# A change to a kernel

A Trainium2 kernel in raw Bass. Each change is traced through the code before it is run; then its result is given, and at the end why.

## The inputs

From the reference program:

~~~python
kernel_name = 'mk_xattn_ffn_d1_seqx_r4_da0f9e'
~~~

The reference program's inputs, by name, type and shape:

~~~text
x: float32 [2, 1024, 256]
ctx_1024: float32 [2, 77, 256]
mask_BxSxS2_ik0: int32 [2, 1024, 77]
L0_xattn_Wq: float32 [256, 256]
L0_xattn_bq: float32 [256]
L0_xattn_Wk: float32 [256, 256]
L0_xattn_bk: float32 [256]
L0_xattn_Wv: float32 [256, 256]
L0_xattn_bv: float32 [256]
L0_xattn_Wo: float32 [256, 256]
L0_xattn_bo: float32 [256]
L0_ffn_ln1_g: float32 [256]
L0_ffn_ln1_b: float32 [256]
L0_ffn_attn_w: float32 [256, 256]
L0_ffn_ln2_g: float32 [256]
L0_ffn_ln2_b: float32 [256]
L0_ffn_gate_w: float32 [8, 256]
L0_ffn_gate_proj: float32 [8, 1024, 256]
L0_ffn_up_proj: float32 [8, 1024, 256]
L0_ffn_down_proj: float32 [8, 256, 1024]
~~~

## The kernel

This version passes the check below. Parts that the changes do not touch are left out, as marked.

~~~python
from contextlib import ExitStack, nullcontext
import concourse.bass as bass
from concourse import mybir
F32 = mybir.dt.float32
F32R = mybir.dt.float32r
I32 = mybir.dt.int32
U32 = mybir.dt.uint32
ALU = mybir.AluOpType
ACT = mybir.ActivationFunctionType
AX_X = mybir.AxisListType.X
P = 128
BATCH, SEQ, D, KEYS = 2, 1024, 256, 77
HEADS, HD = 16, 16
KD = D // P
TOKENS = BATCH * SEQ
TILES = TOKENS // P
HALF_HEADS = HEADS // KD
BANK_HEADS = 512 // KEYS
SCORES = HEADS * KEYS
FULL_BANKS = HEADS // BANK_HEADS
FULL_HEADS = FULL_BANKS * BANK_HEADS
RANKS_AT = (HEADS - FULL_HEADS) * KEYS
CHUNKS = -(-SCORES // P)
LOGITS_AT = HEADS * (HD + 1)
VW = HD + 1
EXPERTS, INTER, TOPK = 8, 1024, 2
IC = INTER // P
FULL_BLOCKS = TOKENS * TOPK // P
BLOCKS = FULL_BLOCKS + EXPERTS - 1
SPARE = EXPERTS - 1
LIST_ROWS = EXPERTS * TOKENS + SPARE * P
LIST_COLS = LIST_ROWS // P
WCOLS = KD * 2 * INTER + IC * D
GU_COLS = KD * 2 * INTER
SPLIT = 2 * WCOLS
GATHERS = 4
PARTS = KD + 1
EPS = 1e-5
NEG = -1e9
SCALE = 1.0 / HD ** 0.5
def chunk_heads(c):
    width = min(P, SCORES - c * P)
    first = c * P // KEYS
    return first, (c * P + width - 1) // KEYS - first + 1
PT_ROUNDS = -(-CHUNKS // 4)
SMALL, CONSTS = 3, 9
CHUNK_SLOTS = max(chunk_heads(c)[1] for c in range(CHUNKS))
class Step(tuple):
    def __new__(cls, n, r, unroll):
        step = super().__new__(cls, (n, r))
        step.unroll = unroll
        return step
    @property
    def par(self):
        return self[1] % 2
def back(it, lag):
    d = it[1] - lag
    return Step(it[0] + d // it.unroll, d % it.unroll, it.unroll)
def number(step):
    return step.unroll * step[0] + step[1]
LN1, XT, QK, PV, PROJ, LN2, MIX, LIST, SCATTER = range(9)
def within(tile, count):
    t = number(tile)
    return not isinstance(t, int) or 0 <= t < count
def wait_count(eng, sem, count):
    if not isinstance(count, int) or count > 0:
        eng.wait_ge(sem, count)
def wait_apart(eng, sem, count, met):
    eng.wait_ge(sem, count)
    eng.sem_inc(met, 1)
def pipeline(eng, body, count, lag, first, unroll=2, begin=0, end=None):
    rounds = ((end or count) - first) // unroll
    for i in range(begin, first):
        body(Step(i // unroll, i % unroll, unroll))
    with eng.Fori(first // unroll, first // unroll + rounds) as n:
        for r in range(unroll):
            body(Step(n, r, unroll))
    for i in range(first + unroll * rounds, count + lag):
        body(Step(i // unroll, i % unroll, unroll))
def xattn_moe(nc, x, ctx, mask, wqT, wkT, wvT, woT, awT, gwT, columns, bv, bo, experts, out):
    with ExitStack() as stack:
        def sb(name, shape, dt=F32):
            return stack.enter_context(nc.sbuf_tensor(name, shape, dt))
        def sem(name):
            return stack.enter_context(nc.semaphore(name))
        z2_rows = nc.dram_tensor("z2_rows", (TOKENS + P, D), F32).ap()
        acc_rows = nc.dram_tensor("acc_rows", (TOKENS + P, D), F32).ap()
        lists = nc.dram_tensor("lists", (LIST_ROWS, 2), I32).ap()
        psum = stack.enter_context(nc.psum_tensor("psum", [P, 8, 512], F32))
        bank = [psum[:, i, :] for i in range(8)]
        ident = sb("ident", [P, P])
# ... lines 92 to 94 left out
        head_of = sb("head_of", [P, HALF_HEADS])
        row_i = sb("row_i", [P, HALF_HEADS], I32)
        row_f = sb("row_f", [P, HALF_HEADS])
        gw_sb = sb("gw", [P, KD, EXPERTS])
        vecs = sb("vecs", [P, 6, KD])
        bq_c, bk_c, g1_c, b1_c, g2_c, b2_c = range(6)
        bv_sb = sb("bv", [P, D])
        bo_sb = sb("bo", [P, D])
# ... lines 103 to 115 left out
        expert_f = sb("expert_f", [P, EXPERTS])
        list_base = sb("list_base", [P, EXPERTS])
# ... lines 118 to 122 left out
        before = sb("before", [P, 2, EXPERTS])
# ... lines 124 to 127 left out
        expert_i = sb("expert_i", [P, EXPERTS], I32)
# ... lines 129 to 132 left out
        fill = sb("fill", [P, LIST_COLS, 2], I32)
        zeros = sb("zeros", [P, D])
        J = BLOCKS + 1
        steps_i = sb("steps_i", [1, J], I32)
        steps = sb("steps", [1, J])
        upto = sb("upto", [1, EXPERTS, EXPERTS])
        cnt = sb("cnt", [1, EXPERTS])
        over = sb("over", [1, EXPERTS, TILES])
# ... lines 141 to 148 left out
        first = sb("first", [1, J])
# ... lines 150 to 157 left out
        w_raw = sb("w_raw", [P, 2 * WCOLS])
# ... lines 159 to 167 left out
        def tile_sb(name, shape):
            return tiles_only.enter_context(nc.sbuf_tensor(name, shape, F32))
        x1_sb = tile_sb("x1_sb", [P, TILES, D])
        x_sb = tile_sb("x_sb", [P, TILES, D])
        k_diag = tile_sb("k_diag", [P, BATCH, KD, HALF_HEADS, KEYS])
        ceil_f = tile_sb("ceil_f", [P, TILES, KEYS])
        mask_i = ceil_f[:, :, :].bitcast(I32)
        s_sb = tile_sb("s_sb", [P, 2, SCORES])
        p_sb = tile_sb("p_sb", [P, 2, SCORES])
        pT = tile_sb("pT", [P, 2, CHUNKS, P])
        v_heads = tile_sb("v_heads", [P, BATCH, HEADS, VW])
        v_chunks = tile_sb("v_chunks", [P, CHUNKS, BATCH, CHUNK_SLOTS, VW])
        ctx_sb = tile_sb("ctx_sb", [P, BATCH, D])
        ctxT = tile_sb("ctxT", [P, KD, BATCH, KEYS])
        wq_sb, wk_sb, wv_sb, wo_sb, aw_sb = (tile_sb(n, [P, KD, D]) for n in ("wq", "wk", "wv", "wo", "aw"))
# ... lines 183 to 190 left out
        x_in = [sem(f"x_in{i}") for i in range(4)]
        ctx_in, mask_in, small_in, wkv_in, wqo_in, aw_in = (
            sem(n) for n in ("ctx_in", "mask_in", "small_in", "wkv_in", "wqo_in", "aw_in"))
        w_in = [sem(f"w_in{i}") for i in range(2)]
        raw_ready = sem("raw_ready")
        w_ready = sem("w_ready")
        dn_hi, gu_hi = sem("dn_hi"), [sem(f"gu_hi{k}") for k in range(KD)]
        consts = sem("consts")
        sel_step, head_step = sem("sel_step"), sem("head_step")
        ctxT_ps, ctxT_done, k_ps, v_ps, k_done, v_done, v_in = (
            sem(n) for n in ("ctxT_ps", "ctxT_done", "k_ps", "v_ps", "k_done", "v_done", "v_in"))
        ceil_step, ceil_done, xb_done = sem("ceil_step"), sem("ceil_done"), sem("xb_done")
        st = [sem(f"st{i}") for i in range(4)]
        var = [sem(f"var{i}") for i in range(4)]
# ... lines 205 to 218 left out
        pad_out, fill_done, fill_out = sem("pad_out"), sem("fill_done"), sem("fill_out")
# ... lines 220 to 224 left out
        iota_done, router_const = sem("iota_done"), sem("router_const")
# ... lines 226 to 241 left out
        def of(tensor, tile):
            return tensor[:, number(tile)]
        def weights(buffer, slot, width, at, cols):
            return buffer[:, bass.ds(slot * width + at, cols)]
        def present(eng, b):
            if not isinstance(number(b), int) or number(b) < FULL_BLOCKS:
                return nullcontext()
            return eng.If(eng.value_load(present_tab[0:1, number(b):number(b) + 1], min_val=0, max_val=1))
# ... lines 250 to 261 left out
        @block.sync
        def _(sp):
            sp.dma_start(ctx_sb[0:KEYS, :, :], ctx.rearrange("b k d -> k b d")).then_inc(ctx_in, 16)
            for w, src in ((wk_sb, wkT), (wv_sb, wvT)):
                sp.dma_start(w[:, :, :], src.rearrange("(k p) n -> p k n", p=P)).then_inc(wkv_in, 16)
            for i in range(4):
                for b in range(BATCH):
                    sp.dma_start(x_sb_pairs[:, 2 * i:2 * i + 2, b, :], x_tiles[:, 2 * i:2 * i + 2, b, :]).then_inc(x_in[i], 16)
            for w, src in ((wq_sb, wqT), (wo_sb, woT)):
                sp.dma_start(w[:, :, :], src.rearrange("(k p) n -> p k n", p=P)).then_inc(wqo_in, 16)
            sp.dma_start(aw_sb[:, :, :], awT.rearrange("(k p) n -> p k n", p=P)).then_inc(aw_in, 16)
            sp.dma_start(gw_sb[:, :, :], gwT.rearrange("(k p) n -> p k n", p=P)).then_inc(aw_in, 16)
            for e in range(2):
                sp.dma_start(w_raw[:, e * WCOLS:(e + 1) * WCOLS], experts[e]).then_inc(w_in[e], 16)
            sp.wait_ge(fill_done, 1)
            sp.dma_start(lists.rearrange("(p c) k -> p c k", p=P), fill[:, :, :]).then_inc(fill_out, 16)
            sp.dma_start(z2_rows[TOKENS:TOKENS + P, :], zeros[:, :]).then_inc(pad_out, 16)
            sp.dma_start(acc_rows[TOKENS:TOKENS + P, :], zeros[:, :]).then_inc(pad_out, 16)
            for e in range(2):
                sp.wait_ge(w_in[e], 16)
                sp.sem_inc(raw_ready, 1)
            def store(t):
                sp.wait_ge(z2_done, number(t) + 1)
                sp.dma_start(z2_tiles[t[0], t[1]], z2[:, t[1], :]).then_inc(z2_out[t[1]], 16)
                sp.wait_ge(acc_done, number(t) + 1)
                sp.dma_start(acc_tiles[t[0], t[1]], of(x_sb, t)).then_inc(acc_out, 16)
            pipeline(sp, store, TILES, 0, 0)
            for e in range(2, EXPERTS):
                sp.wait_ge(w_ready, PARTS * (e - 1))
                sp.dma_start(w_raw[:, e % 2 * WCOLS:(e % 2 + 1) * WCOLS], experts[e]).then_inc(w_in[e % 2], 16)
                sp.wait_ge(w_in[e % 2], 16 * (e // 2 + 1))
                sp.sem_inc(raw_ready, 1)
            every = sp.value_load(added_tab[0:1, 0:1], min_val=16 * FULL_BLOCKS, max_val=16 * BLOCKS)
            sp.wait_ge(added, every)
            for b in range(BATCH):
                sp.dma_start(out_tiles[:, b], acc_tiles[:, b]).then_inc(out_done, 16)
            sp.wait_ge(out_done, 16 * BATCH)
        @block.gpsimd
        def _(pool):
            nc.gpsimd.memset(ident[:, :], 0.0).then_inc(sel_step, 1)
            nc.gpsimd.memset(below[:, :], 0.0).then_inc(sel_step, 1)
            nc.gpsimd.memset(upto[:, :, :], 1.0).then_inc(sel_step, 1)
            nc.gpsimd.memset(ones[:, :], 1.0).then_inc(consts, 1)
            nc.gpsimd.memset(half_neg[:, :], -0.5).then_inc(consts, 1)
            nc.gpsimd.memset(v_heads[:, :, :, HD:VW], 1.0).then_inc(consts, 1)
            nc.gpsimd.memset(v_chunks[:, :, :, :, :], 0.0).then_inc(consts, 1)
            nc.gpsimd.memset(before[:, 0, :], 0.0).then_inc(consts, 1)
            pool.wait_ge(sel_step, 3)
            nc.gpsimd.affine_select(out=ident[:, :], in_=ident[:, :], compare_op=ALU.not_equal, fill=1.0,
                                    base=0, pattern=[[-1, P]], channel_multiplier=1).then_inc(consts, 1)
            nc.gpsimd.affine_select(out=below[:, :], in_=below[:, :], compare_op=ALU.is_ge, fill=1.0,
                                    base=0, pattern=[[-1, P]], channel_multiplier=1).then_inc(consts, 1)
# ... lines 314 to 318 left out
            nc.gpsimd.iota(fill[:, :, 0], pattern=[[1, LIST_COLS]], base=0, channel_multiplier=LIST_COLS).then_inc(iota_done, 1)
            nc.gpsimd.iota(tokens[:, :, :], pattern=[[P, TILES], [0, TOPK]], base=0, channel_multiplier=1).then_inc(iota_done, 1)
            nc.gpsimd.memset(fill[:, :, 1], 0).then_inc(iota_done, 1)
            nc.gpsimd.memset(zeros[:, :], 0.0).then_inc(iota_done, 1)
            pool.wait_ge(small_in, 16 * SMALL)
            for i in range(4):
                pool.wait_ge(x_in[i], 32)
                nc.gpsimd.tensor_tensor(x1_sb[:, 4 * i:4 * i + 4, :], x_sb[:, 4 * i:4 * i + 4, :],
                                        bo_sb[:, :].unsqueeze(1).to_broadcast([P, 4, D]), ALU.add).then_inc(xb_done, 1)
            def inverse_root(norm, t, used=None):
                par = t[1]
                if used is not None:
                    wait_count(pool, used, number(t) - 1)
                wait_apart(pool, var[norm], number(t) + 1, pool_met)
                nc.gpsimd.tensor_scalar(var_eps[norm][:, par:par + 1], mv[norm][:, par, 1:2], EPS, None, ALU.add).then_inc(eps[norm], 1)
                pool.wait_ge(eps[norm], number(t) + 1)
                nc.gpsimd.tensor_tensor(rstd[norm][:, par:par + 1], var_eps[norm][:, par:par + 1], half_neg[:, :], ALU.pow).then_inc(rs[norm], 1)
            pool.wait_ge(fill_out, 16)
            def tiles(it):
                t0, t2, t5, t6, t8 = (back(it, lag) for lag in (LN1, QK, LN2, MIX, SCATTER))
                if within(t5, TILES):
                    inverse_root(1, t5)
                if within(t6, TILES):
                    inverse_root(3, t6)
                if within(t8, TILES):
                    par = t8[1]
                    wait_apart(pool, pair_done, number(t8) + 1, pool_met)
                    for k in range(TOPK):
                        nc.gpsimd.indirect_dma_start(
                            lists, bass.IndirectOffsetOnAxis(ap=pos[:, par, k:k + 1], axis=0),
                            pair[:, par, k, :], None, bounds_check=LIST_ROWS - 1).then_inc(listed[par], 16)
                if within(t5, TILES):
                    inverse_root(2, t5, z_done)
                if within(t6, TILES):
                    pool.wait_ge(h_done, number(t6) + 1)
                    nc.gpsimd.tensor_tensor(of(x_sb, t6), of(x1_sb, t6), h[:, t6[1], :], ALU.add).then_inc(acc_done, 1)
                if within(t0, TILES):
                    inverse_root(0, t0, xn_done)
                if within(t2, TILES):
                    par = t2[1]
                    s3 = s_sb[:, par, :].rearrange("p (h k) -> p h k", h=HEADS)
                    for part, (h0, h1) in enumerate(((0, FULL_HEADS), (FULL_HEADS, HEADS))):
                        pool.wait_ge(max_done, 2 * number(t2) + part + 1)
                        nc.gpsimd.tensor_tensor(s3[:, h0:h1, :], s3[:, h0:h1, :],
                                                s_max[:, par, h0:h1].unsqueeze(2).to_broadcast([P, h1 - h0, KEYS]),
                                                ALU.subtract).then_inc(sub_done, 1)
            pipeline(pool, tiles, TILES, SCATTER, SCATTER)
            def split(slot, expert):
                pool.wait_ge(dn_hi, expert)
                nc.gpsimd.tensor_tensor(weights(split_w, slot, SPLIT, WCOLS + GU_COLS, WCOLS - GU_COLS),
                                        weights(w_raw, slot, WCOLS, GU_COLS, WCOLS - GU_COLS),
                                        weights(split_w, slot, SPLIT, GU_COLS, WCOLS - GU_COLS).bitcast(F32), ALU.subtract).then_inc(w_ready, 1)
# ... lines 371 to 411 left out
        def _(act_e):
            act_e.dma_start(vecs[:, :, :], columns).then_inc(small_in, 16)
            act_e.dma_start(bv_sb[:, :], bv.partition_broadcast(P)).then_inc(small_in, 16)
            act_e.dma_start(bo_sb[:, :], bo.partition_broadcast(P)).then_inc(small_in, 16)
            for b in range(BATCH):
                act_e.dma_start(mask_i.rearrange("p (i b) k -> p i b k", b=2)[:, :, b, :],
                                mask.rearrange("b (i p) k -> p i b k", p=P)[:, :, b, :]).then_inc(mask_in, 16)
            act_e.wait_ge(v_done, 2)
            act_e.wait_ge(consts, CONSTS)
            for c in range(CHUNKS):
                first, n = chunk_heads(c)
                for s in range(first, first + n):
                    k0 = max(0, c * P - s * KEYS)
                    k1 = min(KEYS, (c + 1) * P - s * KEYS)
                    r0 = s * KEYS + k0 - c * P
                    act_e.dma_start(v_chunks[r0:r0 + k1 - k0, c, :, s - first, :],
                                    v_heads[k0:k1, :, s, :]).then_inc(v_in, 16)
            act_e.wait_ge(small_in, 16 * SMALL)
            def tiles(it):
                t0, t1, t2, t3, t4, t5, t6, t7 = (back(it, lag) for lag in (LN1, XT, QK, PV, PROJ, LN2, MIX, LIST))
                def weights_out(r):
                    c0 = 4 * r
                    n = min(4, CHUNKS - c0)
                    act_e.wait_ge(pT_ps, PT_ROUNDS * number(t3) + r + 1)
                    nc.scalar.activation(pT[:, t3[1], c0:c0 + n, :], bank[4 + r % 2][:, 0:n * P], ACT.Copy).then_inc(pT_done, 1)
                def norm_apply(norm, dst, src, t, done):
                    act_e.wait_ge(sh[norm], number(t) + 1)
                    nc.scalar.activation(dst, src, ACT.Identity, bias=shift[norm][:, t[1]:t[1] + 1],
                                         scale=rstd[norm][:, t[1]:t[1] + 1]).then_inc(done, 1)
                if within(t2, TILES):
                    act_e.wait_ge(q_ps, number(t2) + 1)
                    for m in range(KD):
                        nc.scalar.activation(qT[:, t2[1], m, :], bank[6][:, m * P:(m + 1) * P], ACT.Identity,
                                             bias=vecs[:, bq_c, m:m + 1]).then_inc(q_done, 1)
                if within(t3, TILES):
                    weights_out(0)
                    weights_out(1)
                if within(t7, TILES):
                    act_e.wait_ge(gap_done, number(t7) + 1)
                    nc.scalar.activation(e2[:, t7[1], :], gap[:, t7[1], :], ACT.Exp).then_inc(e2_done, 1)
                if within(t4, TILES):
                    act_e.wait_ge(oT_ps, number(t4) + 1)
                    nc.scalar.activation(oT[:, t4[1], :, :], bank[7][:, 0:D], ACT.Copy).then_inc(oT_done, 1)
                if within(t1, TILES):
                    act_e.wait_ge(xnT_ps, number(t1) + 1)
                    nc.scalar.activation(xnT[:, t1[1], :, :], bank[6][:, 0:D], ACT.Copy).then_inc(xnT_done, 1)
                if within(t3, TILES):
                    weights_out(2)
                if within(t6, TILES):
                    act_e.wait_ge(tT_ps, number(t6) + 1)
                    for k in range(KD):
                        nc.scalar.activation(tT[:, t6[1], k, :], bank[3][:, k * P:(k + 1) * P], ACT.Identity,
                                             bias=vecs[:, b2_c, k:k + 1], scale=vecs[:, g2_c, k:k + 1]).then_inc(tT_done, 1)
                if within(t5, TILES):
                    norm_apply(2, z[:, t5[1], :], xf[:, t5[1], :], t5, z_done)
                    act_e.wait_ge(uT_ps, number(t5) + 1)
                    for k in range(KD):
                        nc.scalar.activation(uT[:, t5[1], k, :], bank[5][:, k * P:(k + 1) * P], ACT.Identity,
                                             bias=vecs[:, b1_c, k:k + 1], scale=vecs[:, g1_c, k:k + 1]).then_inc(uT_done, 1)
                if within(t0, TILES):
                    norm_apply(0, xn[:, t0[1], :], of(x_sb, t0), t0, xn_done)
                if within(t2, TILES):
                    for part, (c0, c1) in enumerate(((0, FULL_HEADS * KEYS), (FULL_HEADS * KEYS, SCORES))):
                        act_e.wait_ge(sub_done, 2 * number(t2) + part + 1)
                        nc.scalar.activation(p_sb[:, t2[1], c0:c1], s_sb[:, t2[1], c0:c1], ACT.Exp, scale=SCALE).then_inc(p_done, 1)
            pipeline(act_e, tiles, TILES, LIST, SCATTER)
            def split(slot, expert):
                for k in range(KD):
                    at, cols = k * 2 * INTER, 2 * INTER
                    nc.scalar.activation(weights(split_w, slot, SPLIT, at, cols),
                                         weights(w_raw, slot, WCOLS, at, cols), ACT.Copy).then_inc(gu_hi[k], 1)
# ... lines 483 to 514 left out
            pipeline(act_e, experts_, BLOCKS, 2, 4, GATHERS, end=FULL_BLOCKS)
        @block.vector
        def _(dve):
            dve.wait_ge(ctxT_ps, 1)
            nc.vector.tensor_copy(ctxT[:, :, :, :], bank[0][:, 0:KD * BATCH * KEYS]).then_inc(ctxT_done, 1)
            dve.wait_ge(small_in, 16 * SMALL)
            dve.wait_ge(consts, CONSTS)
            dve.wait_ge(v_ps, 1)
            for b in range(BATCH):
                nc.vector.tensor_tensor(v_heads[0:KEYS, b, :, 0:HD],
                                        bank[2 + b][0:KEYS, 0:D].rearrange("p (h d) -> p h d", h=HEADS),
                                        bv_sb[0:KEYS, :].rearrange("p (h d) -> p h d", h=HEADS), ALU.add).then_inc(v_done, 1)
            nc.vector.tensor_copy(row_f[:, :], row_i[:, :]).then_inc(head_step, 1)
            dve.wait_ge(head_step, 1)
            nc.vector.tensor_scalar(head_of[:, :], row_f[:, :], float(HD), None, ALU.is_lt).then_inc(head_step, 1)
            nc.vector.tensor_scalar(row_f[:, :], row_f[:, :], 0.0, None, ALU.is_ge).then_inc(head_step, 1)
            dve.wait_ge(head_step, 3)
            nc.vector.tensor_tensor(head_of[:, :], head_of[:, :], row_f[:, :], ALU.mult).then_inc(head_step, 1)
            dve.wait_ge(head_step, 4)
            dve.wait_ge(k_ps, 1)
            for m in range(KD):
                for q in range(HALF_HEADS):
                    nc.vector.tensor_scalar(k_diag[:, :, m, q, :],
                                            bank[1][:, m * BATCH * KEYS:(m + 1) * BATCH * KEYS].rearrange("p (b k) -> p b k", b=BATCH),
                                            vecs[:, bk_c, m:m + 1], head_of[:, q:q + 1], ALU.add, ALU.mult).then_inc(k_done, 1)
            dve.wait_ge(mask_in, 32)
            nc.vector.tensor_scalar(ceil_f[:, :, :], mask_i, 0.0, 3e38, ALU.not_equal, ALU.mult).then_inc(ceil_step, 1)
            dve.wait_ge(ceil_step, 1)
            nc.vector.tensor_scalar(ceil_f[:, :, :], ceil_f[:, :, :], NEG / SCALE, None, ALU.add).then_inc(ceil_step, 1)
            dve.wait_ge(ceil_step, 2)
            dve.wait_ge(iota_done, 6)
            nc.vector.tensor_scalar(fill[:, :, 0], fill[:, :, 0], P - 1, TOKENS, ALU.bitwise_and, ALU.bitwise_or).then_inc(fill_done, 1)
            nc.vector.tensor_copy(expert_f[:, :], expert_i[:, :]).then_inc(router_const, 1)
            nc.vector.tensor_copy(steps[:, :], steps_i[:, :]).then_inc(router_const, 1)
            dve.wait_ge(router_const, 2)
            nc.vector.tensor_scalar(list_base[:, :], expert_f[:, :], float(TOKENS), None, ALU.mult).then_inc(router_const, 1)
            for i in range(4):
                dve.wait_ge(x_in[i], 32)
            def norm_stats(norm, src, t):
                nc.vector.bn_stats(stats[:, t[1], :], src).then_inc(st[norm], 1)
            def norm_moments(norm, t):
                wait_apart(dve, st[norm], number(t) + 1, dve_met)
                nc.vector.bn_aggr(mv[norm][:, t[1], :], stats[:, t[1], :]).then_inc(var[norm], 1)
            def norm_shift(norm, t):
                par = t[1]
                dve.wait_ge(rs[norm], number(t) + 1)
                nc.vector.tensor_scalar(shift[norm][:, par:par + 1], mv[norm][:, par, 0:1], rstd[norm][:, par:par + 1], -1.0,
                                        ALU.mult, ALU.mult).then_inc(sh[norm], 1)
            def norm_apply(norm, dst, src, t, done):
                dve.wait_ge(rs[norm], number(t) + 1)
                nc.vector.tensor_scalar(dst, src, mv[norm][:, t[1], 0:1], rstd[norm][:, t[1]:t[1] + 1],
                                        ALU.subtract, ALU.mult).then_inc(done, 1)
            for i in range(4):
                dve.wait_ge(xb_done, i + 1)
            def tiles(it):
                t0, t2, t4, t5, t6, t7 = (back(it, lag) for lag in (LN1, QK, PROJ, LN2, MIX, LIST))
                if within(t5, TILES):
                    dve.wait_ge(wo_ps, number(t5) + 1)
                    nc.vector.tensor_tensor(of(x1_sb, t5), bank[7][:, 0:D], of(x1_sb, t5), ALU.add).then_inc(x1_done, 1)
                if within(t6, TILES):
                    dve.wait_ge(aw_ps, number(t6) + 1)
# ... lines 576 to 626 left out
                if within(t5, TILES):
                    norm_moments(2, t5)
                if within(t0, TILES):
                    norm_stats(0, of(x_sb, t0), t0)
                    norm_moments(0, t0)
                def scores_out(part):
                    s3 = s_sb[:, t2[1], :].rearrange("p (h k) -> p h k", h=HEADS)
                    if part == 0:
                        nc.vector.tensor_tensor(
                            s3[:, 0:FULL_HEADS, :].rearrange("p (g s) k -> p g s k", g=FULL_BANKS),
                            psum[:, 0:FULL_BANKS, 0:BANK_HEADS * KEYS].rearrange("p g (s k) -> p g s k", s=BANK_HEADS),
                            of(ceil_f, t2).unsqueeze(1).unsqueeze(1).to_broadcast([P, FULL_BANKS, BANK_HEADS, KEYS]), ALU.min).then_inc(s_done, 1)
                    else:
                        rest = HEADS - FULL_HEADS
                        nc.vector.tensor_tensor(
                            s3[:, FULL_HEADS:HEADS, :], psum[:, FULL_BANKS, 0:rest * KEYS].rearrange("p (s k) -> p s k", s=rest),
                            of(ceil_f, t2).unsqueeze(1).to_broadcast([P, rest, KEYS]), ALU.min).then_inc(s_done, 1)
                def maxima(part):
                    h0, h1 = ((0, FULL_HEADS), (FULL_HEADS, HEADS))[part]
                    s3 = s_sb[:, t2[1], :].rearrange("p (h k) -> p h k", h=HEADS)
                    dve.wait_ge(s_done, 2 * number(t2) + part + 1)
                    nc.vector.reduce_max(s_max[:, t2[1], h0:h1], s3[:, h0:h1, :], AX_X).then_inc(max_done, 1)
# ... lines 649 to 671 left out
                if within(t7, TILES):
# ... lines 673 to 682 left out
                    nc.vector.tensor_copy(pair[:, par, :, 0], of(tokens, t7))
                    dve.wait_ge(w1_done, n)
                    nc.vector.tensor_tensor(weight[:, 1, 1:2], weight[:, 0, 1:2], e2[:, par, :], ALU.mult).then_inc(pair_done, 1)
            pipeline(dve, tiles, TILES, LIST, SCATTER + 2)
            steps_done = [0]
            def step(instruction):
                steps_done[0] += 1
                instruction.then_inc(tab, 1)
                dve.wait_ge(tab, steps_done[0])
# ... lines 692 to 725 left out
            def split(slot, expert):
                nc.vector.tensor_copy(weights(split_w, slot, SPLIT, GU_COLS, WCOLS - GU_COLS),
                                      weights(w_raw, slot, WCOLS, GU_COLS, WCOLS - GU_COLS)).then_inc(dn_hi, 1)
                leftovers(slot, expert)
# ... lines 730 to 766 left out
        def _(pe):
# ... lines 768 to 780 left out
            for m in range(2):
                for k in range(KD):
                    last = nc.tensor.matmul(bank[1][:, m * BATCH * KEYS:(m + 1) * BATCH * KEYS], wk_sb[:, k, m * P:(m + 1) * P],
                                            ctxT[:, k, :, :].rearrange("p b k -> p (b k)"), start=k == 0, stop=k == KD - 1)
            last.then_inc(k_ps, 1)
            pe.wait_ge(wqo_in, 32)
            pe.wait_ge(k_done, HEADS)
            pe.wait_ge(v_done, 2)
            pe.wait_ge(aw_in, 32)
            def tiles(it):
                t1, t2, t3, t4, t5, t6, t7 = (back(it, lag) for lag in (XT, QK, PV, PROJ, LN2, MIX, LIST))
                def transposed(dst, src):
                    for k in range(KD):
                        done = nc.tensor.transpose(dst[:, k * P:(k + 1) * P], src[:, k * P:(k + 1) * P], ident[:, :])
                    return done
                def row_product(dst, rows_T, w):
                    for k in range(KD):
                        done = nc.tensor.matmul(dst, rows_T[:, k, :], w[:, k, :], start=k == 0, stop=k == KD - 1)
                    return done
                def weights_T(r):
                    for c in range(4 * r, min(4 * r + 4, CHUNKS)):
                        w = min(P, SCORES - c * P)
                        done = nc.tensor.transpose(bank[4 + r % 2][0:w, (c - 4 * r) * P:(c - 4 * r + 1) * P],
                                                   p_sb[:, t3[1], c * P:c * P + w], ident[:, :])
                    return done
# ... lines 806 to 815 left out
                    weights_T(0).then_inc(pT_ps, 1)
                if within(t2, TILES):
                    n, par = number(t2), t2[1]
                    pe.wait_ge(q_done, KD * (n + 1))
                    wait_count(pe, s_done, 2 * n)
                    if within(t7, TILES):
                        wait_count(pe, place_done, number(t7))
# ... lines 823 to 873 left out
                if within(t3, TILES):
                    n, par = number(t3), t3[1]
                    if isinstance(n, int) and n == 0:
                        pe.wait_ge(v_in, 16 * sum(chunk_heads(c)[1] for c in range(CHUNKS)))
                    pe.wait_ge(pT_done, PT_ROUNDS * (n + 1))
                    for c in range(CHUNKS):
                        w = min(P, SCORES - c * P)
# ... lines 881 to 894 left out
            def three_products(dst, hi, lo, parity, at, cols, first, last):
                w_hi = weights(split_w, parity, SPLIT, at, cols)
                w_lo = weights(split_w, parity, SPLIT, WCOLS + at, cols)
                nc.tensor.matmul(dst, hi, w_hi, start=first, stop=False)
                nc.tensor.matmul(dst, hi, w_lo, start=False, stop=False)
                return nc.tensor.matmul(dst, lo, w_hi, start=False, stop=last)
# ... lines 901 to 908 left out
            def experts_(it):
# ... lines 910 to 938 left out
                if within(c, BLOCKS):
                    with present(pe, c):
                        parity_c = pe.value_load(parity_tab[0:1, bass.ds(number(c), 1)], min_val=0, max_val=1)
                        wait_count(pe, y_done, n)
                        for i in range(IC):
                            if i % 4 == 0:
                                pe.wait_ge(aTl_done, 2 * n + i // 4 + 1)
                            last = three_products(bank[7][:, 0:D], aT_hi[:, par, i, :], aT_lo[:, par, i, :], parity_c,
                                                  GU_COLS + i * D, D, i == 0, i == IC - 1)
                        last.then_inc(y_ps, 1)
            pipeline(pe, experts_, BLOCKS, 2, 4, GATHERS, end=FULL_BLOCKS)
_INS = ["x", "ctx", "mask", "wqT", "wkT", "wvT", "woT", "awT", "gwT", "columns", "bv", "bo", "experts"]
def kernel(**inputs):
    import numpy as np
    import concourse.bacc as bacc
    from concourse.bass_utils import run_bass_kernel_spmd
    a = {k: np.asarray(v) for k, v in inputs.items()}
    per_column = ["L0_xattn_bq", "L0_xattn_bk", "L0_ffn_ln1_g", "L0_ffn_ln1_b", "L0_ffn_ln2_g", "L0_ffn_ln2_b"]
    gate_up = np.stack([a["L0_ffn_gate_proj"], a["L0_ffn_up_proj"]], axis=1)
    gate_up = gate_up.reshape(EXPERTS, 2, INTER, KD, P).transpose(0, 4, 3, 1, 2).reshape(EXPERTS, P, KD * 2 * INTER)
    down = a["L0_ffn_down_proj"].reshape(EXPERTS, D, IC, P).transpose(0, 3, 2, 1).reshape(EXPERTS, P, IC * D)
    laid = {
        "x": a["x"], "ctx": a["ctx_1024"], "mask": a["mask_BxSxS2_ik0"],
        "wqT": a["L0_xattn_Wq"].T, "wkT": a["L0_xattn_Wk"].T, "wvT": a["L0_xattn_Wv"].T,
        "woT": a["L0_xattn_Wo"].T, "awT": a["L0_ffn_attn_w"].T, "gwT": a["L0_ffn_gate_w"].T,
        "columns": np.stack([a[n].reshape(KD, P).T for n in per_column], axis=1),
        "bv": a["L0_xattn_bv"], "bo": a["L0_xattn_bo"],
        "experts": np.concatenate([gate_up, down], axis=2),
    }
    nc = bacc.Bacc("TRN2", target_bir_lowering=False, num_devices=1)
    arrays, args = {}, []
    for name in _INS:
        v = np.ascontiguousarray(laid[name])
        arrays[f"in_{name}"] = v
        args.append(nc.dram_tensor(f"in_{name}", v.shape, mybir.dt.from_np(v.dtype), kind="ExternalInput").ap())
    result = nc.dram_tensor("out_x", (BATCH, SEQ, D), F32, kind="ExternalOutput").ap()
    xattn_moe(nc, *args, result)
    r = run_bass_kernel_spmd(nc, [arrays], core_ids=[0])
    return r.results[0]["out_x"]
~~~

## The check

Each version is built for the chip and then run in the instruction-level simulator with its race detector on. The run must end, and the outputs must be finite and agree with the reference within bounds. A version can fail by a data race, a semaphore race, a deadlock, NaN or inf, wrong values, a read of memory that it has not written, or a refusal by the build. The simulator fills memory that was never written with NaN and refuses most reads of bytes that still belong to an earlier tile. The race detector takes semaphore waits and drains, with what follows from them, as order. Queue order serves between TensorE's matmuls and transposes, except in the row-tile case below; on another engine it does not order a compute instruction's write after an earlier compute instruction's read, whatever the distance. It also counts as data races, when nothing orders them, two engines on one PSUM bank and 32-partition quadrant, reads included; two matmuls from different row tiles of one tiling mode into one bank and quadrant; and two Pool instructions in which different Q7 cores both read or both write the same 16 partitions, the cores being counted from each operand's start partition. A wait on an engine's compute instruction covers its earlier compute instructions. Most reads of SBUF or PSUM bytes last written under another tensor's name are refused, padding included.

## Change 1, to the kernel above

~~~diff
--- before.py
+++ after.py
@@ -42,8 +42,13 @@
     width = min(P, SCORES - c * P)
     first = c * P // KEYS
     return first, (c * P + width - 1) // KEYS - first + 1
+def slot_rows():
+    import numpy as np
+    head = (np.arange(CHUNKS)[None, :] * P + np.arange(P)[:, None]) // KEYS
+    first = np.array([chunk_heads(c)[0] for c in range(CHUNKS)])
+    return (head[:, :, None] == first[None, :, None] + np.arange(CHUNK_SLOTS)).astype(np.float32)
 PT_ROUNDS = -(-CHUNKS // 4)
-SMALL, CONSTS = 3, 9
+SMALL, CONSTS = 4, 8
 CHUNK_SLOTS = max(chunk_heads(c)[1] for c in range(CHUNKS))
 class Step(tuple):
     def __new__(cls, n, r, unroll):
@@ -77,7 +82,7 @@
             body(Step(n, r, unroll))
     for i in range(first + unroll * rounds, count + lag):
         body(Step(i // unroll, i % unroll, unroll))
-def xattn_moe(nc, x, ctx, mask, wqT, wkT, wvT, woT, awT, gwT, columns, bv, bo, experts, out):
+def xattn_moe(nc, x, ctx, mask, wqT, wkT, wvT, woT, awT, gwT, columns, bv, bo, slot_rows, experts, out):
     with ExitStack() as stack:
         def sb(name, shape, dt=F32):
             return stack.enter_context(nc.sbuf_tensor(name, shape, dt))
@@ -85,6 +90,7 @@
             return stack.enter_context(nc.semaphore(name))
         z2_rows = nc.dram_tensor("z2_rows", (TOKENS + P, D), F32).ap()
         acc_rows = nc.dram_tensor("acc_rows", (TOKENS + P, D), F32).ap()
+        v_rows = nc.dram_tensor("v_rows", (SCORES, BATCH * VW), F32).ap()
         lists = nc.dram_tensor("lists", (LIST_ROWS, 2), I32).ap()
         psum = stack.enter_context(nc.psum_tensor("psum", [P, 8, 512], F32))
         bank = [psum[:, i, :] for i in range(8)]
@@ -175,7 +181,9 @@
         s_sb = tile_sb("s_sb", [P, 2, SCORES])
         p_sb = tile_sb("p_sb", [P, 2, SCORES])
         pT = tile_sb("pT", [P, 2, CHUNKS, P])
-        v_heads = tile_sb("v_heads", [P, BATCH, HEADS, VW])
+        v_heads = tile_sb("v_heads", [P, HEADS, BATCH, VW])
+        v_flat = tile_sb("v_flat", [P, CHUNKS, BATCH, VW])
+        slots = tile_sb("slots", [P, CHUNKS, CHUNK_SLOTS])
         v_chunks = tile_sb("v_chunks", [P, CHUNKS, BATCH, CHUNK_SLOTS, VW])
         ctx_sb = tile_sb("ctx_sb", [P, BATCH, D])
         ctxT = tile_sb("ctxT", [P, KD, BATCH, KEYS])
@@ -197,8 +205,8 @@
         dn_hi, gu_hi = sem("dn_hi"), [sem(f"gu_hi{k}") for k in range(KD)]
         consts = sem("consts")
         sel_step, head_step = sem("sel_step"), sem("head_step")
-        ctxT_ps, ctxT_done, k_ps, v_ps, k_done, v_done, v_in = (
-            sem(n) for n in ("ctxT_ps", "ctxT_done", "k_ps", "v_ps", "k_done", "v_done", "v_in"))
+        ctxT_ps, ctxT_done, k_ps, v_ps, k_done, v_done, v_out, v_in, v_split = (
+            sem(n) for n in ("ctxT_ps", "ctxT_done", "k_ps", "v_ps", "k_done", "v_done", "v_out", "v_in", "v_split"))
         ceil_step, ceil_done, xb_done = sem("ceil_step"), sem("ceil_done"), sem("xb_done")
         st = [sem(f"st{i}") for i in range(4)]
         var = [sem(f"var{i}") for i in range(4)]
@@ -262,30 +270,41 @@
         @block.sync
         def _(sp):
             sp.dma_start(ctx_sb[0:KEYS, :, :], ctx.rearrange("b k d -> k b d")).then_inc(ctx_in, 16)
-            for w, src in ((wk_sb, wkT), (wv_sb, wvT)):
-                sp.dma_start(w[:, :, :], src.rearrange("(k p) n -> p k n", p=P)).then_inc(wkv_in, 16)
-            for i in range(4):
+            def load_x(i):
                 for b in range(BATCH):
                     sp.dma_start(x_sb_pairs[:, 2 * i:2 * i + 2, b, :], x_tiles[:, 2 * i:2 * i + 2, b, :]).then_inc(x_in[i], 16)
-            for w, src in ((wq_sb, wqT), (wo_sb, woT)):
-                sp.dma_start(w[:, :, :], src.rearrange("(k p) n -> p k n", p=P)).then_inc(wqo_in, 16)
-            sp.dma_start(aw_sb[:, :, :], awT.rearrange("(k p) n -> p k n", p=P)).then_inc(aw_in, 16)
-            sp.dma_start(gw_sb[:, :, :], gwT.rearrange("(k p) n -> p k n", p=P)).then_inc(aw_in, 16)
-            for e in range(2):
-                sp.dma_start(w_raw[:, e * WCOLS:(e + 1) * WCOLS], experts[e]).then_inc(w_in[e], 16)
+            load_x(0)
+            for w, src, done in ((wv_sb, wvT, wkv_in), (wk_sb, wkT, wkv_in), (wq_sb, wqT, wqo_in)):
+                sp.dma_start(w[:, :, :], src.rearrange("(k p) n -> p k n", p=P)).then_inc(done, 16)
+            load_x(1)
+            for w, src, done in ((wo_sb, woT, wqo_in), (aw_sb, awT, aw_in), (gw_sb, gwT, aw_in)):
+                sp.dma_start(w[:, :, :], src.rearrange("(k p) n -> p k n", p=P)).then_inc(done, 16)
+            sp.wait_ge(v_done, BATCH)
+            sp.dma_start(v_rows.rearrange("(h k) v -> k h v", k=KEYS),
+                         v_heads[0:KEYS, :, :, :].rearrange("k h b v -> k h (b v)")).then_inc(v_out, 16)
+            load_x(2)
+            load_x(3)
+            sp.wait_ge(v_out, 16)
+            last = CHUNKS - 1
+            sp.dma_start(v_flat[:, 0:last, :, :].rearrange("p c b v -> p c (b v)"),
+                         v_rows[0:last * P, :].rearrange("(c p) v -> p c v", p=P)).then_inc(v_in, 16)
+            sp.dma_start(v_flat[0:SCORES - last * P, last, :, :].rearrange("p b v -> p (b v)"), v_rows[last * P:SCORES, :]).then_inc(v_in, 16)
             sp.wait_ge(fill_done, 1)
             sp.dma_start(lists.rearrange("(p c) k -> p c k", p=P), fill[:, :, :]).then_inc(fill_out, 16)
             sp.dma_start(z2_rows[TOKENS:TOKENS + P, :], zeros[:, :]).then_inc(pad_out, 16)
             sp.dma_start(acc_rows[TOKENS:TOKENS + P, :], zeros[:, :]).then_inc(pad_out, 16)
+            sp.wait_ge(v_in, 32)
             for e in range(2):
-                sp.wait_ge(w_in[e], 16)
-                sp.sem_inc(raw_ready, 1)
+                sp.dma_start(w_raw[:, e * WCOLS:(e + 1) * WCOLS], experts[e]).then_inc(w_in[e], 16)
             def store(t):
                 sp.wait_ge(z2_done, number(t) + 1)
                 sp.dma_start(z2_tiles[t[0], t[1]], z2[:, t[1], :]).then_inc(z2_out[t[1]], 16)
                 sp.wait_ge(acc_done, number(t) + 1)
                 sp.dma_start(acc_tiles[t[0], t[1]], of(x_sb, t)).then_inc(acc_out, 16)
             pipeline(sp, store, TILES, 0, 0)
+            for e in range(2):
+                sp.wait_ge(w_in[e], 16)
+                sp.sem_inc(raw_ready, 1)
             for e in range(2, EXPERTS):
                 sp.wait_ge(w_ready, PARTS * (e - 1))
                 sp.dma_start(w_raw[:, e % 2 * WCOLS:(e % 2 + 1) * WCOLS], experts[e]).then_inc(w_in[e % 2], 16)
@@ -304,7 +323,6 @@
             nc.gpsimd.memset(ones[:, :], 1.0).then_inc(consts, 1)
             nc.gpsimd.memset(half_neg[:, :], -0.5).then_inc(consts, 1)
             nc.gpsimd.memset(v_heads[:, :, :, HD:VW], 1.0).then_inc(consts, 1)
-            nc.gpsimd.memset(v_chunks[:, :, :, :, :], 0.0).then_inc(consts, 1)
             nc.gpsimd.memset(before[:, 0, :], 0.0).then_inc(consts, 1)
             pool.wait_ge(sel_step, 3)
             nc.gpsimd.affine_select(out=ident[:, :], in_=ident[:, :], compare_op=ALU.not_equal, fill=1.0,
@@ -320,11 +338,11 @@
             nc.gpsimd.iota(tokens[:, :, :], pattern=[[P, TILES], [0, TOPK]], base=0, channel_multiplier=1).then_inc(iota_done, 1)
             nc.gpsimd.memset(fill[:, :, 1], 0).then_inc(iota_done, 1)
             nc.gpsimd.memset(zeros[:, :], 0.0).then_inc(iota_done, 1)
-            pool.wait_ge(small_in, 16 * SMALL)
-            for i in range(4):
+            def add_bias(i):
                 pool.wait_ge(x_in[i], 32)
                 nc.gpsimd.tensor_tensor(x1_sb[:, 4 * i:4 * i + 4, :], x_sb[:, 4 * i:4 * i + 4, :],
                                         bo_sb[:, :].unsqueeze(1).to_broadcast([P, 4, D]), ALU.add).then_inc(xb_done, 1)
+            pool.wait_ge(small_in, 16 * SMALL)
             def inverse_root(norm, t, used=None):
                 par = t[1]
                 if used is not None:
@@ -333,7 +351,6 @@
                 nc.gpsimd.tensor_scalar(var_eps[norm][:, par:par + 1], mv[norm][:, par, 1:2], EPS, None, ALU.add).then_inc(eps[norm], 1)
                 pool.wait_ge(eps[norm], number(t) + 1)
                 nc.gpsimd.tensor_tensor(rstd[norm][:, par:par + 1], var_eps[norm][:, par:par + 1], half_neg[:, :], ALU.pow).then_inc(rs[norm], 1)
-            pool.wait_ge(fill_out, 16)
             def tiles(it):
                 t0, t2, t5, t6, t8 = (back(it, lag) for lag in (LN1, QK, LN2, MIX, SCATTER))
                 if within(t5, TILES):
@@ -342,6 +359,8 @@
                     inverse_root(3, t6)
                 if within(t8, TILES):
                     par = t8[1]
+                    if isinstance(number(t8), int) and number(t8) == 0:
+                        pool.wait_ge(fill_out, 16)
                     wait_apart(pool, pair_done, number(t8) + 1, pool_met)
                     for k in range(TOPK):
                         nc.gpsimd.indirect_dma_start(
@@ -354,6 +373,8 @@
                     nc.gpsimd.tensor_tensor(of(x_sb, t6), of(x1_sb, t6), h[:, t6[1], :], ALU.add).then_inc(acc_done, 1)
                 if within(t0, TILES):
                     inverse_root(0, t0, xn_done)
+                    if isinstance(number(t0), int) and number(t0) < 4:
+                        add_bias(number(t0))
                 if within(t2, TILES):
                     par = t2[1]
                     s3 = s_sb[:, par, :].rearrange("p (h k) -> p h k", h=HEADS)
@@ -413,19 +434,10 @@
             act_e.dma_start(vecs[:, :, :], columns).then_inc(small_in, 16)
             act_e.dma_start(bv_sb[:, :], bv.partition_broadcast(P)).then_inc(small_in, 16)
             act_e.dma_start(bo_sb[:, :], bo.partition_broadcast(P)).then_inc(small_in, 16)
+            act_e.dma_start(slots[:, :, :], slot_rows).then_inc(small_in, 16)
             for b in range(BATCH):
                 act_e.dma_start(mask_i.rearrange("p (i b) k -> p i b k", b=2)[:, :, b, :],
                                 mask.rearrange("b (i p) k -> p i b k", p=P)[:, :, b, :]).then_inc(mask_in, 16)
-            act_e.wait_ge(v_done, 2)
-            act_e.wait_ge(consts, CONSTS)
-            for c in range(CHUNKS):
-                first, n = chunk_heads(c)
-                for s in range(first, first + n):
-                    k0 = max(0, c * P - s * KEYS)
-                    k1 = min(KEYS, (c + 1) * P - s * KEYS)
-                    r0 = s * KEYS + k0 - c * P
-                    act_e.dma_start(v_chunks[r0:r0 + k1 - k0, c, :, s - first, :],
-                                    v_heads[k0:k1, :, s, :]).then_inc(v_in, 16)
             act_e.wait_ge(small_in, 16 * SMALL)
             def tiles(it):
                 t0, t1, t2, t3, t4, t5, t6, t7 = (back(it, lag) for lag in (LN1, XT, QK, PV, PROJ, LN2, MIX, LIST))
@@ -515,41 +527,10 @@
             pipeline(act_e, experts_, BLOCKS, 2, 4, GATHERS, end=FULL_BLOCKS)
         @block.vector
         def _(dve):
+            dve.wait_ge(iota_done, 6)
+            nc.vector.tensor_scalar(fill[:, :, 0], fill[:, :, 0], P - 1, TOKENS, ALU.bitwise_and, ALU.bitwise_or).then_inc(fill_done, 1)
             dve.wait_ge(ctxT_ps, 1)
             nc.vector.tensor_copy(ctxT[:, :, :, :], bank[0][:, 0:KD * BATCH * KEYS]).then_inc(ctxT_done, 1)
-            dve.wait_ge(small_in, 16 * SMALL)
-            dve.wait_ge(consts, CONSTS)
-            dve.wait_ge(v_ps, 1)
-            for b in range(BATCH):
-                nc.vector.tensor_tensor(v_heads[0:KEYS, b, :, 0:HD],
-                                        bank[2 + b][0:KEYS, 0:D].rearrange("p (h d) -> p h d", h=HEADS),
-                                        bv_sb[0:KEYS, :].rearrange("p (h d) -> p h d", h=HEADS), ALU.add).then_inc(v_done, 1)
-            nc.vector.tensor_copy(row_f[:, :], row_i[:, :]).then_inc(head_step, 1)
-            dve.wait_ge(head_step, 1)
-            nc.vector.tensor_scalar(head_of[:, :], row_f[:, :], float(HD), None, ALU.is_lt).then_inc(head_step, 1)
-            nc.vector.tensor_scalar(row_f[:, :], row_f[:, :], 0.0, None, ALU.is_ge).then_inc(head_step, 1)
-            dve.wait_ge(head_step, 3)
-            nc.vector.tensor_tensor(head_of[:, :], head_of[:, :], row_f[:, :], ALU.mult).then_inc(head_step, 1)
-            dve.wait_ge(head_step, 4)
-            dve.wait_ge(k_ps, 1)
-            for m in range(KD):
-                for q in range(HALF_HEADS):
-                    nc.vector.tensor_scalar(k_diag[:, :, m, q, :],
-                                            bank[1][:, m * BATCH * KEYS:(m + 1) * BATCH * KEYS].rearrange("p (b k) -> p b k", b=BATCH),
-                                            vecs[:, bk_c, m:m + 1], head_of[:, q:q + 1], ALU.add, ALU.mult).then_inc(k_done, 1)
-            dve.wait_ge(mask_in, 32)
-            nc.vector.tensor_scalar(ceil_f[:, :, :], mask_i, 0.0, 3e38, ALU.not_equal, ALU.mult).then_inc(ceil_step, 1)
-            dve.wait_ge(ceil_step, 1)
-            nc.vector.tensor_scalar(ceil_f[:, :, :], ceil_f[:, :, :], NEG / SCALE, None, ALU.add).then_inc(ceil_step, 1)
-            dve.wait_ge(ceil_step, 2)
-            dve.wait_ge(iota_done, 6)
-            nc.vector.tensor_scalar(fill[:, :, 0], fill[:, :, 0], P - 1, TOKENS, ALU.bitwise_and, ALU.bitwise_or).then_inc(fill_done, 1)
-            nc.vector.tensor_copy(expert_f[:, :], expert_i[:, :]).then_inc(router_const, 1)
-            nc.vector.tensor_copy(steps[:, :], steps_i[:, :]).then_inc(router_const, 1)
-            dve.wait_ge(router_const, 2)
-            nc.vector.tensor_scalar(list_base[:, :], expert_f[:, :], float(TOKENS), None, ALU.mult).then_inc(router_const, 1)
-            for i in range(4):
-                dve.wait_ge(x_in[i], 32)
             def norm_stats(norm, src, t):
                 nc.vector.bn_stats(stats[:, t[1], :], src).then_inc(st[norm], 1)
             def norm_moments(norm, t):
@@ -564,11 +545,11 @@
                 dve.wait_ge(rs[norm], number(t) + 1)
                 nc.vector.tensor_scalar(dst, src, mv[norm][:, t[1], 0:1], rstd[norm][:, t[1]:t[1] + 1],
                                         ALU.subtract, ALU.mult).then_inc(done, 1)
-            for i in range(4):
-                dve.wait_ge(xb_done, i + 1)
             def tiles(it):
                 t0, t2, t4, t5, t6, t7 = (back(it, lag) for lag in (LN1, QK, PROJ, LN2, MIX, LIST))
                 if within(t5, TILES):
+                    if isinstance(number(t5), int) and number(t5) == 0:
+                        dve.wait_ge(xb_done, 4)
                     dve.wait_ge(wo_ps, number(t5) + 1)
                     nc.vector.tensor_tensor(of(x1_sb, t5), bank[7][:, 0:D], of(x1_sb, t5), ALU.add).then_inc(x1_done, 1)
                 if within(t6, TILES):
@@ -627,6 +608,10 @@
                 if within(t5, TILES):
                     norm_moments(2, t5)
                 if within(t0, TILES):
+                    if isinstance(number(t0), int):
+                        dve.wait_ge(x_in[number(t0) // 4], 32)
+                        if number(t0) == SCATTER:
+                            dve.wait_ge(x_in[3], 32)
                     norm_stats(0, of(x_sb, t0), t0)
                     norm_moments(0, t0)
                 def scores_out(part):
@@ -683,7 +668,45 @@
                     nc.vector.tensor_copy(pair[:, par, :, 0], of(tokens, t7))
                     dve.wait_ge(w1_done, n)
                     nc.vector.tensor_tensor(weight[:, 1, 1:2], weight[:, 0, 1:2], e2[:, par, :], ALU.mult).then_inc(pair_done, 1)
-            pipeline(dve, tiles, TILES, LIST, SCATTER + 2)
+            for i in range(QK):
+                tiles(Step(0, i, 2))
+            dve.wait_ge(small_in, 16 * SMALL)
+            dve.wait_ge(consts, CONSTS)
+            dve.wait_ge(v_ps, 1)
+            for b in range(BATCH):
+                nc.vector.tensor_tensor(v_heads[0:KEYS, :, b, 0:HD],
+                                        bank[2 + b][0:KEYS, 0:D].rearrange("p (h d) -> p h d", h=HEADS),
+                                        bv_sb[0:KEYS, :].rearrange("p (h d) -> p h d", h=HEADS), ALU.add).then_inc(v_done, 1)
+            nc.vector.tensor_copy(row_f[:, :], row_i[:, :]).then_inc(head_step, 1)
+            dve.wait_ge(head_step, 1)
+            nc.vector.tensor_scalar(head_of[:, :], row_f[:, :], float(HD), None, ALU.is_lt).then_inc(head_step, 1)
+            nc.vector.tensor_scalar(row_f[:, :], row_f[:, :], 0.0, None, ALU.is_ge).then_inc(head_step, 1)
+            dve.wait_ge(head_step, 3)
+            nc.vector.tensor_tensor(head_of[:, :], head_of[:, :], row_f[:, :], ALU.mult).then_inc(head_step, 1)
+            dve.wait_ge(head_step, 4)
+            dve.wait_ge(k_ps, 1)
+            for m in range(KD):
+                for q in range(HALF_HEADS):
+                    nc.vector.tensor_scalar(k_diag[:, :, m, q, :],
+                                            bank[1][:, m * BATCH * KEYS:(m + 1) * BATCH * KEYS].rearrange("p (b k) -> p b k", b=BATCH),
+                                            vecs[:, bk_c, m:m + 1], head_of[:, q:q + 1], ALU.add, ALU.mult).then_inc(k_done, 1)
+            dve.wait_ge(mask_in, 32)
+            nc.vector.tensor_scalar(ceil_f[:, :, :], mask_i, 0.0, 3e38, ALU.not_equal, ALU.mult).then_inc(ceil_step, 1)
+            dve.wait_ge(ceil_step, 1)
+            nc.vector.tensor_scalar(ceil_f[:, :, :], ceil_f[:, :, :], NEG / SCALE, None, ALU.add).then_inc(ceil_step, 1)
+            dve.wait_ge(ceil_step, 2)
+            nc.vector.tensor_copy(expert_f[:, :], expert_i[:, :]).then_inc(router_const, 1)
+            nc.vector.tensor_copy(steps[:, :], steps_i[:, :]).then_inc(router_const, 1)
+            dve.wait_ge(router_const, 2)
+            nc.vector.tensor_scalar(list_base[:, :], expert_f[:, :], float(TOKENS), None, ALU.mult).then_inc(router_const, 1)
+            dve.wait_ge(v_in, 32)
+            for c0, c1, rows_ in ((0, CHUNKS - 1, P), (CHUNKS - 1, CHUNKS, SCORES - (CHUNKS - 1) * P)):
+                shape = [rows_, c1 - c0, CHUNK_SLOTS, VW]
+                for b in range(BATCH):
+                    nc.vector.tensor_tensor(v_chunks[0:rows_, c0:c1, b, :, :],
+                                            v_flat[0:rows_, c0:c1, b, :].unsqueeze(2).to_broadcast(shape),
+                                            slots[0:rows_, c0:c1, :].unsqueeze(3).to_broadcast(shape), ALU.mult).then_inc(v_split, 1)
+            pipeline(dve, tiles, TILES, LIST, SCATTER + 2, begin=QK)
             steps_done = [0]
             def step(instruction):
                 steps_done[0] += 1
@@ -784,8 +807,6 @@
                                             ctxT[:, k, :, :].rearrange("p b k -> p (b k)"), start=k == 0, stop=k == KD - 1)
             last.then_inc(k_ps, 1)
             pe.wait_ge(wqo_in, 32)
-            pe.wait_ge(k_done, HEADS)
-            pe.wait_ge(v_done, 2)
             pe.wait_ge(aw_in, 32)
             def tiles(it):
                 t1, t2, t3, t4, t5, t6, t7 = (back(it, lag) for lag in (XT, QK, PV, PROJ, LN2, MIX, LIST))
@@ -816,6 +837,9 @@
                     weights_T(0).then_inc(pT_ps, 1)
                 if within(t2, TILES):
                     n, par = number(t2), t2[1]
+                    if isinstance(n, int) and n == 0:
+                        pe.wait_ge(k_done, HEADS)
+                        pe.wait_ge(ceil_step, 2)
                     pe.wait_ge(q_done, KD * (n + 1))
                     wait_count(pe, s_done, 2 * n)
                     if within(t7, TILES):
@@ -874,7 +898,7 @@
                 if within(t3, TILES):
                     n, par = number(t3), t3[1]
                     if isinstance(n, int) and n == 0:
-                        pe.wait_ge(v_in, 16 * sum(chunk_heads(c)[1] for c in range(CHUNKS)))
+                        pe.wait_ge(v_split, 2 * BATCH)
                     pe.wait_ge(pT_done, PT_ROUNDS * (n + 1))
                     for c in range(CHUNKS):
                         w = min(P, SCORES - c * P)
@@ -947,7 +971,7 @@
                                                   GU_COLS + i * D, D, i == 0, i == IC - 1)
                         last.then_inc(y_ps, 1)
             pipeline(pe, experts_, BLOCKS, 2, 4, GATHERS, end=FULL_BLOCKS)
-_INS = ["x", "ctx", "mask", "wqT", "wkT", "wvT", "woT", "awT", "gwT", "columns", "bv", "bo", "experts"]
+_INS = ["x", "ctx", "mask", "wqT", "wkT", "wvT", "woT", "awT", "gwT", "columns", "bv", "bo", "slot_rows", "experts"]
 def kernel(**inputs):
     import numpy as np
     import concourse.bacc as bacc
@@ -962,7 +986,7 @@
         "wqT": a["L0_xattn_Wq"].T, "wkT": a["L0_xattn_Wk"].T, "wvT": a["L0_xattn_Wv"].T,
         "woT": a["L0_xattn_Wo"].T, "awT": a["L0_ffn_attn_w"].T, "gwT": a["L0_ffn_gate_w"].T,
         "columns": np.stack([a[n].reshape(KD, P).T for n in per_column], axis=1),
-        "bv": a["L0_xattn_bv"], "bo": a["L0_xattn_bo"],
+        "bv": a["L0_xattn_bv"], "bo": a["L0_xattn_bo"], "slot_rows": slot_rows(),
         "experts": np.concatenate([gate_up, down], axis=2),
     }
     nc = bacc.Bacc("TRN2", target_bir_lowering=False, num_devices=1)
~~~

### Trace

1. The hunks in order.
- `slot_rows()` builds a 0/1 table [128, CHUNKS, CHUNK_SLOTS]; SMALL goes 3→4, CONSTS 9→8.
- There is a new argument `slot_rows` and a new DRAM tensor `v_rows` (1232, 34).
- `v_heads` becomes head-major; `v_flat` and `slots` are new in SBUF; semaphores `v_out` and `v_split` are new.
- SP: loads reordered, `v_heads` sent through `v_rows` to `v_flat`, expert loads after `v_in`, `raw_ready` increments moved after the stores.
- Pool: memset of `v_chunks` removed; bias adds moved into `tiles` at t0 = 0..3; `fill_out` wait moved into the t8 branch.
- ACT: one more load; `v_done`/`consts` waits and the `v_chunks` DMAs removed.
- DVE: fill first, steps 0 and 1 next, then the setup, then four `v_chunks` products, then the pipeline from QK.
- PE: waits for `k_done`, `v_done` moved or dropped; `ceil_step` and `v_split` waits added.
- Host: input list extended.

2. Counts. `small_in` gets vecs, bv, bo and slots: 4 × 16 = 64 = 16 * SMALL. `consts` loses one memset, so 9 − 1 = 8. `k_done` receives KD * HALF_HEADS = 2 × 8 = 16 = HEADS. `v_done` gets 2 = BATCH. `v_in` gets two DMAs, 32. `v_split` gets 2 chunk groups × 2 batches = 4 = `2 * BATCH`. All agree.

3. Values of the V path. SCORES = 16 × 77 = 1232, CHUNKS = 10, the last chunk has 1232 − 1152 = 80 rows. Row h*77+k of `v_rows` holds `v_heads[k, h, :, :]`, and `v_flat[p, c]` takes row c*128+p. The product with `slots` keeps the value only where (c*128+p)//77 equals first+slot, and writes finite zeros elsewhere. Does PE read rows 80..127 of chunk 9, which nobody writes? The printed `w = min(P, SCORES - c * P)` gives 80 there; the matmul itself is left out. The operands have at most three free dimensions and are all in SBUF, at start partition 0.

4. V ordering. The ones column is a Pool memset; DVE does `dve.wait_ge(consts, CONSTS)` before the two adds that raise `v_done`; SP waits `v_done` before storing. The read back follows `sp.wait_ge(v_out, 16)`, and DVE multiplies after `dve.wait_ge(v_in, 32)`. A DMA reading what another wrote needs the full completion count, which is what the Trainium skill's DMA page demands. This chain is closed.

5. Could the new order deadlock? SP reaches `v_done` after x groups 0 and 1 and all six weights. DVE steps 0 and 1 need only `x_in[0]`, Pool's `inverse_root(0, ...)` and its own work. Pool step 1 executes `add_bias(1)`, whose group 1 is issued before SP blocks. Pool step 2 needs `var[0]` ≥ 3, which DVE supplies after setup. PE needs `wqo_in` 32 and `aw_in` 32, both issued before the `v_done` wait. SP then gives groups 2 and 3 and `v_in`. No cycle shows in the printed lines.

6. PSUM with the loosened PE waits. DVE setup reads banks 1, 2 and 3. PE's scores go into banks 0..2, and t2 = 0 now has `pe.wait_ge(k_done, HEADS)`, whose last increment follows the `v_done` adds on DVE. The visible earlier results are in bank 6. In the printed lines bank 3 is next used for t6, much later. Lines 806 to 815 are left out; nothing printed conflicts.

7. x tiles. DVE at t0 = 0..3 waits `x_in[0]`, 4..7 `x_in[1]`, 8 and 9 `x_in[2]`; t0 = 8 also waits `x_in[3]`. DVE's pipeline has first = SCATTER + 2 = 10, so t0 = 8 is a Python int and both waits are emitted before the loop covers 10..15. Pool's t0 = 0..3 are ints too, since its first is 8. Pool's later write of `x_sb` at t6 waits `h_done`, from DVE, which passed `xb_done` 4 at t5 = 0 (step 5, an int). The write after the bias read is ordered.

8. `half_neg`: is it ordered before Pool's `pow` now that the early `fill_out` wait is gone? DVE starts with `dve.wait_ge(iota_done, 6)`, which covers earlier Pool memsets, and Pool waits `var[norm]` from DVE. That holds.

9. The `fill_out` wait: is it emitted at all? The lines are `if isinstance(number(t8), int) and number(t8) == 0: pool.wait_ge(fill_out, 16)`, under `within(t8, TILES)`, in `pipeline(pool, tiles, TILES, SCATTER, SCATTER)`. Here first = 8 and unroll = 2.
- Prologue: it = 0..7, t8 = −8..−1, all ints; `within` is false, so the branch is skipped.
- Loop: rounds = (16 − 8) // 2 = 4, `eng.Fori(4, 8)`. it = 8 is n = 4, r = 0. `back` gives n + (0 − 8)//2 = n − 4, and `number` is an expression on the loop register. `within` lets it through because it is not an int; by the same test the new condition is false.
- Epilogue: it = 16..23, t8 = 8..15, ints, never 0.
So t8 = 0 occurs only as a loop expression, and the wait is never issued. DVE's guard at step 7 works because its loop starts at 10; this one misses by one step.

10. What else orders the fill before the scatter? SP issues `sp.dma_start(lists.rearrange(...), fill[:, :, :]).then_inc(fill_out, 16)`, writing every row of `lists`. Pool's `indirect_dma_start(lists, ...)` writes rows of the same tensor after `pair_done` only. `pair_done` comes from DVE; `fill_done` precedes the fill DMA and says nothing of its landing. SP's later `v_in` wait is for other DMAs, and `z2_out` or `acc_out` completions come from later DMAs. The Trainium skill's DMA page says completion is not FIFO per issuing engine and nothing orders DMAs across the 16 engines, and before tile 0's scatter Pool has waited for none of these later counts, itself or through DVE. Parts of DVE's `tiles` are left out; no printed wait on `fill_out` remains.

11. Consequence. Two DMAs, on the SP and Pool queues, write the same DRAM bytes without order. In time the fill probably lands long before step 8, so values would likely come out right; the race detector judges by waits, however, and every schedule lacks this one.

12. Forecast: the V path, counts, waits for x and setup order hold. The one fault found is the guard in the t8 branch that never fires, leaving the fill and the scatter of `lists` unordered. A data race is expected, first met at Pool's scatter of tile 0.

Verdict before the run: it fails with a data race (chance of passing: 8 in 100).

### Result

The version failed with a data race.

~~~text
RaceCondition: Single-core race (core 0)
WRITE(lists) without proper synchronization with prior op WRITE(lists) that updates fill_out to 16, but this WRITE only waited on fill_out >= 0. Both are SDMA packets (numbered per (queue, engine) ring, over the whole run, in the order their producers registered them): prior is packets on HWDGE queue of SP (qSPDynamicHW) engines 0,1,2,3,4,5,6,7,8,9,10,11,12,13,14,15 (#18 on engine 0); current is packet #0 on SWDGE queue 0 (qPoolDynamic) engine 0: different DMA queues, and nothing but a waited semaphore orders packets across queues. Remedy: wait the earlier DMA's semaphore before issuing the la [cut]
Prior Instruction I-73 :  SP DMACopy wait:S[fill_done]>=1 out=[dt.int32@lists_set:[[270, 128], [1, 270]]] in=[dt.int32@fill_set:[[270, 128], [1, 270]]] queue=qSPDynamicHW mode=Copy oob_is_err=True cce_op=AluOpType.bypass single_packet=False ant_dge_precooked=True  update:S[fill_out]+=16
Current Instruction I-342 :  PL DMACopy out=[dt.int32@lists_set:[[2, 17280], [1, 2]]] in=[dt.int32@pair_set:[[8, 128], [1, 2]], dt.int32@pos_set:[[4, 128], [1, 1]], R[Pool_val_17279_340]] queue=qPoolDynamic mode=Copy oob_is_err=True cce_op=AluOpType.bypass single_packet=False ant_dge_precooked=False  update:S[listed0]+=16
~~~

## Trying a fix

Steps 9 and 10 found this. The message pairs SP's I-73, which updates `fill_out` to 16, with Pool's I-342, which only waited on `fill_out >= 0`. Pool needs the wait in an emitted step before its loop; ahead of the pipeline it would likely deadlock through `v_done`, so step 7 serves.

~~~diff
--- before.py
+++ after.py
@@ -360,6 +360,4 @@
                 if within(t8, TILES):
                     par = t8[1]
-                    if isinstance(number(t8), int) and number(t8) == 0:
-                        pool.wait_ge(fill_out, 16)
                     wait_apart(pool, pair_done, number(t8) + 1, pool_met)
                     for k in range(TOPK):
@@ -376,4 +374,6 @@
                     if isinstance(number(t0), int) and number(t0) < 4:
                         add_bias(number(t0))
+                    if isinstance(number(t0), int) and number(t0) == SCATTER - 1:
+                        pool.wait_ge(fill_out, 16)
                 if within(t2, TILES):
                     par = t2[1]
~~~

Pool's prologue runs steps 0 to 7 as ints, so the new guard fires once, at `t0` = 7, before the loop holding every first scatter. SP's fill DMA depends on `v_done`, which needs Pool only through its first two steps, so no cycle should arise. Count 16 is the single DMA's full increment. The remaining risk is a second race, hidden so far, in the left-out lines or the expert phase; it seems modest. Chance of passing: 87 in 100.

The patched version passed the check.

The run confirms that the wait now precedes the scatters and that nothing stalls in the check; the patched version was not run on a chip. It cures the fault. The wait comes one trip before it is needed, so Pool's subtractions of trip 7 also stand behind the fill. Giving Pool's pipeline `SCATTER + 2` as `first`, as DVE's has, would let the old guard fire.

Two remarks need correcting. The loop does not hold "every first scatter": tiles 8 to 15 scatter in the tail. And `v_done` needs more of Pool than "its first two steps": `dve.wait_ge(consts, CONSTS)` counts its setup too. The deadlock called likely rests on left-out DVE lines.

## Why change 1 failed

The rule that decides is in the Trainium skill's page "DMA: Bandwidth & Descriptors": nothing orders DMAs across engines, and only a waited completion count shows that the data has landed. Before the change, the unconditional wait ahead of Pool's `tiles` supplied it. A chip has the same missing order, and a late fill would overwrite scattered entries; whether its timing ever does so was not run.

The trace in hindsight. Step 9 decided it by running the prologue, loop and tail of Pool's pipeline; step 10 then ruled out the other printed orders.

Step 3's doubt about rows 80 to 127 of the last chunk and step 6's about the banks rested partly on left-out lines; the patched version leaves both places untouched and passes, which settles them for the check. The remark in step 11 that the fill probably lands early is a guess that no run tested.

To carry over. When a one-time wait moves into a pipelined body behind an `isinstance(..., int)` guard, compare the lag with the trip at which the hardware loop begins: if that stage's tile 0 falls on a trip of the hardware loop, its first included, where its number is a loop expression and not an int, the wait is never emitted.
